# A change to a kernel

A Trainium2 kernel in Tile for eight cores. Each change is traced through the code before it is run; then its result is given, and at the end why.

## The inputs

From the reference program:

~~~python
kernel_name = 'mk_adaln_d2_jaxref_r8_30acf8'
~~~

The reference program's inputs, by name, type and shape, before any split over the cores:

~~~text
L0_attn_x: bfloat16 [4, 512, 256]
L0_attn_Wq: bfloat16 [256, 256]
L0_attn_Wk: bfloat16 [256, 256]
L0_attn_Wv: bfloat16 [256, 256]
L0_attn_Wo: bfloat16 [256, 256]
L0_attn_bo: bfloat16 [256]
L0_ffn_w_gate: bfloat16 [1024, 256]
L0_ffn_w_up: bfloat16 [1024, 256]
L0_ffn_w_down: bfloat16 [256, 1024]
L0_c: bfloat16 [4, 256]
L0_wmod: bfloat16 [256, 1536]
L1_attn_Wq: bfloat16 [1024, 256]
L1_attn_Wkv: bfloat16 [2048, 256]
L1_attn_q_scale: bfloat16 [128]
L1_attn_k_scale: bfloat16 [128]
L1_attn_Wg: bfloat16 [8, 256]
L1_attn_bg: bfloat16 [8]
L1_attn_Wo: bfloat16 [256, 1024]
L1_ffn_router_w: bfloat16 [8, 256]
L1_ffn_gate_up_proj: bfloat16 [8, 256, 1024]
L1_ffn_down_proj: bfloat16 [8, 512, 256]
L1_ffn_shared_gate_w: bfloat16 [256, 512]
L1_ffn_shared_up_w: bfloat16 [256, 512]
L1_ffn_shared_down_w: bfloat16 [512, 256]
L1_c: bfloat16 [4, 256]
L1_wmod: bfloat16 [256, 1536]
~~~

## The kernel

This version passes the check below. Parts that the changes do not touch are left out, as marked.

~~~python
from contextlib import ExitStack
import numpy as np
import ml_dtypes
from concourse import bass, mybir
from concourse.libnrt import (
    PhysicalAddress,
    get_dma_mask_from_physical,
    logical_to_physical_core_id,
)
from concourse.kernels.custom_comms.operand import DstId, remote_transfer
from concourse.kernels.custom_comms.mesh import tile_mesh_allgather_device
BF = mybir.dt.bfloat16
F32 = mybir.dt.float32
F32R = mybir.dt.float32r
HF = mybir.dt.float16
AF = mybir.ActivationFunctionType
ALU = mybir.AluOpType
AX = mybir.AxisListType
ET = mybir.EngineType
NEG = -1e30
I32 = mybir.dt.int32
GROUPS = [list(range(8))]
def input_shard_spec():
    ab = ("core_a", "core_b")
    return {
        "L0_attn_x": (ab, None, None),
        "L0_c": (ab, None),
        "L1_c": (ab, None),
        "L0_attn_Wq": (None, "hbm"),
        "L0_attn_Wk": (None, "hbm"),
        "L0_attn_Wv": (None, "hbm"),
    }
def _split3(v):
    bf = ml_dtypes.bfloat16
    v = v.astype(np.float32)
    a = v.astype(bf)
    r = v - a.astype(np.float32)
    b = r.astype(bf)
    c = (r - b.astype(np.float32)).astype(bf)
    return a, b, c
def _const_tables():
    bf = ml_dtypes.bfloat16
    i = np.arange(128)[:, None]
    j = np.arange(128)[None, :]
    wide = np.arange(256)[None, :]
    base = np.zeros((128, 896), np.float32)
    base[:, 0:128] = np.eye(128)
    base[:, 128:256] = np.where(j <= i, 0.0, NEG)
    win = np.where((wide >= i) & (wide <= i + 64), 0.0, NEG)
    base[:, 256:512] = win
    base[:, 768:896] = np.eye(128) * 0.0078125
    tab_a = np.stack([base, base])
    tab_a[0, :, 512:768] = np.where(wide >= 64, win, NEG)
    tab_a[1, :, 512:768] = win
    tab_b = np.zeros((2, 32, 1152), bf)
    pos = np.arange(512).astype(np.float32)
    for par in range(2):
# ... lines 58 to 63 left out
        tab_b[par, 24, 0:512] = 1
    return tab_a.astype(bf), tab_b
def kernel(tc, ins, outs):
    nc = tc.nc
# ... lines 68 to 77 left out
    with (
        tc.sbuf_pool(name="work", bufs=1) as S,
        tc.sbuf_pool(name="rot", bufs=2) as R,
    ):
        pools = {}
        def bank(nm, shape=(128, 512), dt=F32, tag="b"):
            return pools[tag].tile(list(shape), dt, name=nm, tag=tag)
        mid = bank
        stack = ExitStack()
        def phase(nm, **bufs):
            stack.close()
            for tag, n in bufs.items():
                pools[tag] = stack.enter_context(tc.psum_pool(name="p" + tag + nm, bufs=n))
        phase("a", b=2, t=1, o=1, f=2)
        x4 = S.tile([128, 4, 256], BF, name="x4", tag="tg2a")
# ... lines 93 to 97 left out
        c2 = S.tile([128, 2, 2], BF, name="c2")
        nc.scalar.dma_start(out=c2[:, 0, :], in_=ins["L0_c"][0, :].rearrange("(p t) -> p t", t=2))
        nc.scalar.dma_start(out=c2[:, 1, :], in_=ins["L1_c"][0, :].rearrange("(p t) -> p t", t=2))
        idall = S.tile([128, 130], F32, name="id32")
        id32 = idall[:, 0:128]
        wm0a = S.tile([128, 2, 512], BF, name="wm0a")
        wm0b = S.tile([128, 2, 1024], BF, name="wm0b", tag="tgva")
        wm1 = S.tile([128, 2, 1536], BF, name="wm1", tag="tg12a")
        def wm(L, t, m):
            if L:
                return wm1[:, t, 256 * m : 256 * m + 256]
            if m < 2:
                return wm0a[:, t, 256 * m : 256 * m + 256]
            return wm0b[:, t, 256 * m - 512 : 256 * m - 256]
        wm0 = ins["L0_wmod"][:, :].rearrange("(p t) f -> p t f", t=2)
        nc.sync.dma_start(out=wm0a[:], in_=wm0[:, :, 0:512])
        wqkv = S.tile([128, 3, 2, 128], BF, name="wqkv")
# ... lines 115 to 117 left out
        cb = S.tile([32, 1152], BF, name="cb", tag="tg3b")
        nc.sync.dma_start(out=cb[:], in_=cb_d[bass.ds(par, 1), :, :].rearrange("o p f -> p (o f)"))
        ca = S.tile([128, 896], BF, name="ca")
        nc.sync.dma_start(out=ca[:], in_=ca_d[bass.ds(par, 1), :, :].rearrange("o p f -> p (o f)"))
        nc.sync.dma_start(out=wm0b[:], in_=wm0[:, :, 512:1536])
        wo0 = S.tile([128, 2, 256], BF, name="wo0")
        nc.sync.dma_start(out=wo0[:], in_=ins["L0_attn_Wo"][:, :].rearrange("(s p) f -> p s f", s=2))
        bo = S.tile([128, 256], BF, name="bo")
        nc.sync.dma_start(out=bo[:], in_=ins["L0_attn_bo"][:].unsqueeze(0).to_broadcast([128, 256]))
        xw = S.tile([128, 3, 256], BF, name="xw")
# ... lines 128 to 132 left out
        gu_n = S.tile([128, 2, 4, 2, 256], BF, name="gu_n", tag="tg8a")
        for i, nm in enumerate(("L0_ffn_w_gate", "L0_ffn_w_up")):
            nc.sync.dma_start(out=gu_n[:, i], in_=ins[nm][:, :].rearrange("(k p t) d -> p k t d", p=128, t=2))
        wd_n = S.tile([128, 2, 1024], BF, name="wd_n", tag="tg4a")
        nc.sync.dma_start(out=wd_n[:], in_=ins["L0_ffn_w_down"][:, :].rearrange("(t p) h -> p t h", p=128))
        qkv_n = S.tile([128, 24, 256], BF, name="qkv_n", tag="tg12b")
        nc.sync.dma_start(out=qkv_n[:, 0:8], in_=ins["L1_attn_Wq"][:, :].rearrange("(h p) d -> p h d", p=128))
        nc.sync.dma_start(out=qkv_n[:, 8:24], in_=ins["L1_attn_Wkv"][:, :].rearrange("(h p) d -> p h d", p=128))
        wo_n = S.tile([128, 2, 1024], BF, name="wo_n", tag="tg4b")
        nc.sync.dma_start(out=wo_n[:], in_=ins["L1_attn_Wo"][:, :].rearrange("(t p) m -> p t m", p=128))
        rg_n = S.tile([16, 256], BF, name="rg_n")
        nc.sync.dma_start(out=rg_n[0:8, :], in_=ins["L1_attn_Wg"][:, :])
        nc.sync.dma_start(out=rg_n[8:16, :], in_=ins["L1_ffn_router_w"][:, :])
        bg = S.tile([128, 8], BF, name="bg")
        nc.sync.dma_start(out=bg[:], in_=ins["L1_attn_bg"][:].unsqueeze(0).to_broadcast([128, 8]))
        qks = S.tile([128, 2], BF, name="qks")
# ... lines 149 to 152 left out
        def load_expert(e):
            nc.sync.dma_start(
                out=egl[e // 6][:, e % 6], in_=ins["L1_ffn_gate_up_proj"][e].rearrange("(p t) f -> p t f", t=2)
            )
            nc.sync.dma_start(
                out=edl[e // 4][:, e % 4], in_=ins["L1_ffn_down_proj"][e].rearrange("(j p) f -> p j f", p=128)
            )
        egl[0] = S.tile([128, 6, 2, 1024], BF, name="egu0")
        edl[0] = S.tile([128, 4, 4, 256], BF, name="edn0")
# ... lines 162 to 167 left out
        mhalf = S.tile([128, 8], F32, name="mhalf")
        nc.vector.memset(mhalf[:], -0.5)
        mone = S.tile([128, 4], F32, name="mone")
        nc.gpsimd.memset(mone[:], -1.0)
        ones_b = S.tile([128, 128], BF, name="ones_b")
        nc.vector.memset(ones_b[:], 1.0)
        ones_r = S.tile([128, 2], F32R, name="ones_r")
        nc.vector.memset(ones_r[:].bitcast(F32), 1.0)
        modc, gat, rgat, scol = [None, None], [None, None], [None, None], [None, None]
        def silu_col(L):
            th = S.tile([128, 2], F32, name=f"th{L}")
            nc.scalar.activation(th[:], c2[:, L, :], AF.Tanh, scale=0.5)
            sc = S.tile([128, 2], F32, name=f"sc{L}")
            nc.vector.scalar_tensor_tensor(sc[:], th[:], 1.0, c2[:, L, :], ALU.add, ALU.mult)
            scb = S.tile([128, 2], HF, name=f"scb{L}")
            nc.vector.tensor_scalar(scb[:], sc[:], 0.5, None, ALU.mult)
            scol[L] = scb
        def modulation(L, m0, m1):
# ... lines 186 to 198 left out
            def evac():
                nc.vector.tensor_copy(mc[:, m0:m1].rearrange("p a b -> p (a b)"), pc[:, 0 : 2 * n])
                for m in range(m0, m1):
                    if m in (1, 4):
                        eng = nc.vector if m1 == 2 else nc.gpsimd
                        eng.tensor_scalar(mc[:, m, :], mc[:, m, :], 1.0, None, ALU.add)
                if m1 == 6 and L == 0:
                    gate_cols(L)
            return evac
        gmt = [None, None]
        def gate_cols(L):
            g = modc[L][:].rearrange("p (a b) c -> p a b c", b=3)[:, :, 2, :]
            gm = S.tile([128, 2, 2, 2], F32, name=f"gm{L}")
            gmt[L] = gm
            hi = S.tile([128, 2, 2], F32, name=f"ghi{L}")
            lo = S.tile([128, 2, 2], F32, name=f"glo{L}")
            sg = S.tile([128, 2, 2], F32, name=f"gsgn{L}")
            P = nc.gpsimd
# ... lines 217 to 225 left out
            gd = nc.dram_tensor(f"gate_rows{L}", [4, 256], F32)
# ... lines 227 to 230 left out
            gt = S.tile([128, 2, 2, 256], F32, name=f"gt{L}")
# ... lines 232 to 236 left out
        for L in range(2):
            modc[L] = S.tile([128, 6, 2], F32, name=f"mc{L}")
        def rsqrt(out, x, nm, shape):
            t1 = S.tile(shape, F32, name=nm + "t1")
            t2 = S.tile(shape, F32, name=nm + "t2")
            V = nc.vector
            steps = [
                lambda: V.tensor_scalar(out.bitcast(I32), x.bitcast(I32), -0.5, float(0x5F3759DF), ALU.mult, ALU.add)
            ]
            for _ in range(2):
                steps.append(lambda: V.scalar_tensor_tensor(t1[:], out, -0.5, out, ALU.mult, ALU.mult))
                steps.append(lambda: V.tensor_tensor(t2[:], t1[:], x, ALU.mult))
                steps.append(lambda: V.scalar_tensor_tensor(out, t2[:], 1.5, out, ALU.add, ALU.mult))
            return steps
        def layernorm_T(nm, tiles, emit, cols, pair=False, wide=False, after_stats=None, before_emit=None):
            n = len(tiles)
            st = S.tile([128, n, 6], F32, name=nm + "st")
            mv = S.tile([128, n, 2], F32, name=nm + "mv")
# ... lines 255 to 261 left out
            ve = S.tile([128, n], F32, name=nm + "ve")
            nc.vector.tensor_scalar(ve[:], mv[:, :, 1], 1e-5, None, ALU.add)
            rs = S.tile([128, n], F32, name=nm + "rs")
            nc.gpsimd.tensor_tensor(rs[:], ve[:], mhalf[:, 0:n], ALU.pow)
            nmr = S.tile([128, n], F32, name=nm + "nmr")
            nc.vector.scalar_tensor_tensor(nmr[:], mv[:, :, 0], -1.0, rs[:], ALU.mult, ALU.mult)
            total = sum(P for _, P in tiles)
            if pair:
                pts = [mid(nm + "pt", (128, 512))]
            else:
                pts = [bank(nm + "pt", tag="f" if wide else "b") for _ in range(2)]
            for i, (ap, P) in enumerate(tiles):
                xn = R.tile([128, 256], BF if pair else F32, name=nm + "xn", tag="xn", bufs=3)
# ... lines 275 to 282 left out
                dst = slice(cols[i], cols[i] + P)
                if pair:
                    nc.tensor.transpose(pts[0][:, dst], xn[0:P, :].bitcast(F32), id32[0:P, 0:P])
                else:
# ... lines 287 to 289 left out
            if before_emit:
                before_emit()
            if pair:
                pv = pts[0][:, 0:total].bitcast(BF).rearrange("p (t u) -> p t u", u=2)
                emit(0, pv[:, :, 0])
# ... lines 295 to 298 left out
        def mod_dve(out, src, mc, s_i, c_i, two):
            nc.vector.tensor_scalar(
                out, src, mc[:, c_i, two : two + 1], mc[:, s_i, two : two + 1], ALU.mult, ALU.add
            )
        def mod_act(out, src, mc, s_i, c_i, two):
            nc.scalar.activation(
                out, src, AF.Identity, bias=mc[:, s_i, two : two + 1], scale=mc[:, c_i, two : two + 1]
            )
        def mod_into(hT, mc, s_i, c_i):
            def emit(two, src):
                n = src.shape[-1]
                (mod_dve, mod_act)[two](hT[:, two, 0:n], src, mc, s_i, c_i, two)
            return emit
        hT = S.tile([128, 2, 2, 512], BF, name="hT", tag="tg_woT")
        h32 = [None, None]
        def emit_a0(two, src):
            h32[two] = R.tile([128, 512], F32, name="h32", tag="r2k", bufs=6)
            if two == 0:
                mod_dve(h32[0][:], src, modc[0], 0, 1, two)
                return
            mod_act(h32[1][:], src, modc[0], 0, 1, two)
            nc.scalar.copy(hT[:, 0, 0, :], h32[0][:])
            nc.vector.tensor_copy(hT[:, 0, 1, :], h32[1][:])
            nc.vector.tensor_tensor(hT[:, 1, 0, :], h32[0][:], hT[:, 0, 0, :], ALU.subtract)
            nc.gpsimd.tensor_tensor(hT[:, 1, 1, :], h32[1][:], hT[:, 0, 1, :], ALU.subtract)
            silu_col(1)
        wz = S.tile([128, 512], BF, name="wz")
        nc.vector.memset(wz[:], 0.0)
        def warm_pe(n, tag="b"):
            pwm = bank("pwm", tag=tag)
            for k in range(n):
                nc.tensor.matmul(pwm[:], ones_b[:], wz[:], start=True, stop=True, skip_group_check=True)
        wpad = S.tile([128, 2, 2, 8, 64], BF, name="wpad", tag="tg2c")
        nc.vector.memset(wpad[:], 0.0)
# ... lines 333 to 335 left out
        def a0_after():
            silu_col(0)
            for qk in range(2):
                for two in range(2):
                    src = wqkv[:, qk, two, :].rearrange("p (l d) -> p l d", d=16)
                    nc.scalar.activation(
                        wpad[:, qk, two, :, 0:48].rearrange("p l (r d) -> p l r d", d=16),
                        src.unsqueeze(2).to_broadcast([128, 8, 3, 16]), AF.Copy, scale=1.0 if qk else 0.25,
                    )
        def a0_before():
            modulation(0, 0, 2)()
        layernorm_T(
            "a0", [(x4[:, t, :], 128) for t in range(4)], emit_a0, [0, 128, 256, 384], wide=True,
            after_stats=a0_after, before_emit=a0_before,
        )
        QK = S.tile([128, 4, 2, 512], BF, name="QK", tag="tgQK")
        warm_pe(5)
        def proj_pair(p):
            pq = [None, None]
            for qk in (1, 0):
# ... lines 356 to 364 left out
                sel = 640 + 128 * p if qk else 512
                nc.tensor.matmul(pq[qk][:], cb[0:32, sel : sel + 128], cb[0:32, 0:512], start=False, stop=True)
            for qk in (1, 0):
                hi = R.tile([128, 512], BF, name="hi", tag="hi", bufs=2)
# ... lines 369 to 372 left out
        vhl = S.tile([128, 4, 8, 33], BF, name="vhl", tag="tgsgu")
        nc.gpsimd.memset(vhl[:, :, :, 32:33], 1.0)
        def proj_v():
            pv_ = bank("pv", (128, 4, 128), tag="f")
            for t in range(4):
                for two in range(2):
                    for hl in range(2):
                        nc.tensor.matmul(
                            pv_[:, t, :], hT[:, hl, two, 128 * t : 128 * t + 128], wqkv[:, 2, two, :],
                            start=(two == 0 and hl == 0), stop=(two == 1 and hl == 1),
                        )
            pvv = pv_[:].rearrange("p t (l d) -> p t l d", d=16)
            nc.scalar.copy(vhl[:, :, :, 0:16], pvv)
            nc.vector.tensor_tensor(vhl[:, :, :, 16:32], pvv, vhl[:, :, :, 0:16], ALU.subtract)
        fill = []
        pools["ftag"] = "f"
        def pair_T(nm, blocks, n):
            out = S.tile([128, n, 2, 128], BF, name=nm, tag="tg_" + nm)
            def group(b0):
                m = min(4, n - b0)
                pt = bank("ptw", (128, 4, 2, 128), BF, tag=pools["ftag"])
                for b in range(m):
                    src = blocks[b0 + b].rearrange("p (q u) -> p q u", u=2)
                    for two in range(2):
                        nc.tensor.transpose(pt[:, b, two, :], src[:, :, two], idb)
                copy = nc.scalar.copy
                return lambda: copy(out[:, b0 : b0 + m], pt[:, 0:m])
            for b0 in range(0, n, 4):
                fill.append(lambda b0=b0: group(b0))
            return out
        guT = pair_T("guT", [gu_n[:, i, k, t, :] for i in range(2) for k in range(4) for t in range(2)], 16)
        wdT = pair_T("wdT", [wd_n[:, t, 256 * k : 256 * k + 256] for k in range(4) for t in range(2)], 8)
        early, fill = fill, []
        qkvT = pair_T("qkvT", [qkv_n[:, h, :] for h in range(24)], 24)
        woT = S.tile([128, 8, 256], BF, name="woT", tag="tg_woT")
        def wo_fill(t):
            pt = bank("ptwo", (128, 8, 128), BF, tag=pools["ftag"])
            for h in range(8):
                nc.tensor.transpose(pt[:, h, :], wo_n[:, t, 128 * h : 128 * h + 128], idb)
            return lambda: nc.scalar.copy(woT[:, :, 128 * t : 128 * t + 128], pt[:])
        fill.append(lambda: wo_fill(0))
        fill.append(lambda: wo_fill(1))
        rgT = S.tile([128, 16, 2], BF, name="rgT")
        def rg_fill():
            prg = bank("prg", (128, 16), tag="f")
            nc.tensor.transpose(prg[:, 0:16], rg_n[:, :].bitcast(F32), id32[0:16, 0:16])
            return lambda: nc.vector.tensor_copy(rgT[:].rearrange("p a b -> p (a b)").bitcast(F32), prg[:, 0:16])
        late, g = fill, early
        fill = [lambda: modulation(0, 2, 6)] + g + [lambda: modulation(1, 0, 6), rg_fill]
        ctxp = S.tile([128, 576, 2], BF, name="ctxp")
        nc.gpsimd.memset(ctxp[:, 0:64, :], 0.0)
# ... lines 424 to 426 left out
        def stage_scores(u):
# ... lines 428 to 431 left out
            for b in range(2):
                nc.tensor.matmul(
                    ps[:, half * b : half * b + half, q0 : q0 + 128], idb,
                    causal.unsqueeze(1).to_broadcast([128, half, 128]), start=True, stop=False, skip_group_check=True,
                )
            for i in range(half):
                for b in range(2):
                    l = hl[half * b + i]
                    o = 64 * (l % 2)
                    nc.tensor.matmul(
                        ps[:, half * b + i, 0:n], QK[o : o + 64, l // 2, 0, q0 : q0 + 128], QK[o : o + 64, l // 2, 1, 0:n],
                        start=False, stop=True, tile_position=(o, 0), skip_group_check=True,
                    )
            nm = R.tile([128, 4], F32, name="nm", tag="nm", bufs=3)
            nc.vector.tensor_reduce(nm[:, 0:nh], ps[:, :, 0:n], AX.X, ALU.max, negate=True)
            st_nm[u] = nm
            st_p[u] = R.tile([128, 1024], HF, name="P", tag="r2k", bufs=6)
            return ps
        def stage_exp(u, ps):
            qt, hl = units[u]
            n = 128 * (qt + 1)
            for i in range(len(hl)):
                nc.scalar.activation(
                    st_p[u][:, n * i : n * i + n], ps[:, i, 0:n], AF.Exp, bias=st_nm[u][:, i : i + 1]
                )
        def stage_transpose(u):
            qt, hl = units[u]
            nb = (qt + 1) * len(hl)
            pt = pools["t"].tile([128, 8, 128], HF, name="pt", tag="t")
            pT = R.tile([128, 8, 128], HF, name="pTa", tag="r2k", bufs=6)
            for b in range(nb):
                nc.tensor.transpose(pt[:, b, :], st_p[u][:, 128 * b : 128 * b + 128], idh)
            nc.vector.tensor_copy(pT[:, 0:nb], pt[:, 0:nb])
            st_pt[u] = pT
        def stage_pv(u):
# ... lines 467 to 469 left out
            if first:
                st_po[qt] = pools["o"].tile([128, 8, 33], F32, name="po", tag="o")
            po = st_po[qt]
            for i, l in enumerate(hl):
                for kt in range(nk):
                    nc.tensor.matmul(
                        po[:, l, :], st_pt[u][:, i * nk + kt, :], vhl[:, kt, l, :],
                        start=(first and i == 0 and kt == 0), stop=(kt == nk - 1), skip_group_check=True,
                    )
            if 7 not in hl:
                return []
            cx = R.tile([128, 8, 16], F32, name="cx", tag="cx")
            def divide():
                ri = R.tile([128, 8], F32, name="ri", tag="ri")
                nc.vector.reciprocal(ri[:], po[:, :, 32])
                ct = R.tile([128, 8, 32], F32, name="ct", tag="ct")
                nc.vector.tensor_tensor(
                    ct[:], po[:, :, 0:32], ri[:].unsqueeze(2).to_broadcast([128, 8, 32]), ALU.mult
                )
                nc.vector.tensor_tensor(cx[:], ct[:, :, 0:16], ct[:, :, 16:32], ALU.add)
            c0 = 64 + 128 * qt
            pcx = []
            def turn():
                pcx.append(bank("pcx", (128, 128), tag="f"))
                nc.tensor.transpose(pcx[0][:], cx[:].rearrange("p a b -> p (a b)"), id32)
            def store():
                nc.scalar.copy(ctxp[:, c0 : c0 + 128, 0], pcx[0][:])
                nc.vector.tensor_tensor(
                    ctxp[:, c0 : c0 + 128, 1], pcx[0][:], ctxp[:, c0 : c0 + 128, 0], ALU.subtract
                )
            divide()
            return [turn, store]
        TT = [(0, 128, 64), (1, 128, 192), (2, 64, 0)]
        x1 = S.tile([128, 3, 256], F32, name="x1", tag="tgx1")
        tmpx = S.tile([128, 256], F32, name="tmpx", tag="tgbog")
        xb = S.tile([128, 3, 256], F32, name="xb", tag="tg3")
        def add_base(psum_ap, base_ap, P):
            nc.tensor.matmul(psum_ap, id32[0:P, 0:P], base_ap, start=True, stop=False, skip_group_check=True)
        nu = len(units)
        proj_pair(0)
# ... lines 510 to 513 left out
        for k in range(nu + 2):
# ... lines 515 to 531 left out
            if k >= 2:
                for f in [q.pop(0) for q in fin if q]:
                    f()
                fin.append(stage_pv(k - 2))
            if evac:
                evac()
# ... lines 538 to 544 left out
        for i, P, _ in TT:
            nc.tensor.matmul(
                pyx[0:P, 256 * i : 256 * i + 256], id32[0:P, 0:P], xb[0:P, i, :],
                start=(i != 1), stop=False, skip_group_check=True,
            )
        while fill:
# ... lines 551 to 554 left out
        junk = S.tile([128, 4], F32, name="junk")
        nc.scalar.activation(junk[0:64, 0:1], mhalf[0:64, 0:1], AF.Silu)
        ctxr = S.tile([128, 2, 320, 2], BF, name="ctxr")
        with tc.collective(replica_groups=GROUPS, shared_outs=[ctxr[:]], sems=1, stream="pair") as cc:
            for arm in tc.SwitchCoreId([ET.Pool]):
                me = arm.logical % 8
                base = arm.logical - me
                sp = me % 2
                transfers, taken = [], 0
                for r in (me, me ^ 1):
                    ph = logical_to_physical_core_id(base + r, arm.node_id_4, trn_type="TRN2")
                    free = get_dma_mask_from_physical(arm.pa.phys, ph) & ~taken
                    mine = [e for e in range(16) if free >> e & 1][:8]
# ... lines 568 to 570 left out
                    o = 256 * (r % 2)
                    transfers.append(
                        remote_transfer(
                            dst_ids=[DstId(rid=pa.rid, pnc=pa.pnc)],
# ... lines 575 to 583 left out
        for i, P, c0 in TT:
            py = pyx[:, 256 * i : 256 * i + 256]
            for s in range(2):
                for hl in range(2):
                    nc.tensor.matmul(
                        py[0:P, :], ctxr[:, s, c0 : c0 + P, hl], wo0[:, s, :],
                        start=False, stop=(s == 1 and hl == 1), skip_group_check=True,
                    )
        for i, P, c0 in TT:
# ... lines 593 to 600 left out
        x1g = S.tile([128, 3, 256], F32, name="x1g", tag="tg3")
# ... lines 602 to 607 left out
        sgu = S.tile([128, 2, 2, 512], BF, name="sgu", tag="tgsgu")
        nc.sync.dma_start(out=sgu[:, 0], in_=ins["L1_ffn_shared_gate_w"][:, :].rearrange("(p t) f -> p t f", t=2))
        nc.sync.dma_start(out=sgu[:, 1], in_=ins["L1_ffn_shared_up_w"][:, :].rearrange("(p t) f -> p t f", t=2))
        sdn = S.tile([128, 4, 256], BF, name="sdn", tag="tg2a")
        nc.sync.dma_start(out=sdn[:], in_=ins["L1_ffn_shared_down_w"][:, :].rearrange("(j p) f -> p j f", p=128))
        egl[1] = S.tile([128, 2, 2, 1024], BF, name="egu1", tag="tgQK")
        edl[1] = S.tile([128, 4, 4, 256], BF, name="edn1", tag="tg8a")
        for e in range(4, 8):
            load_expert(e)
        COLS = [0, 128, 256]
        h2T = S.tile([128, 2, 320], BF, name="h2T")
        def base_f0():
            for i, P, _ in TT:
                nc.tensor.matmul(
                    pyl[i][0:P, :], id32[0:P, 0:P], x1g[0:P, i, :], start=(i != 1), stop=False, skip_group_check=True
                )
        layernorm_T("f0", [(x1[0:P, i, :], P) for i, P, _ in TT], mod_into(h2T, modc[0], 3, 4), COLS, pair=True, after_stats=lambda: warm_pe(2), before_emit=base_f0)
        gT = S.tile([128, 8, 320], BF, name="gT", tag="tg5a")
        for j in range(8):
            pg_ = mid("pg_", (128, 320))
            pu_ = mid("pu_", (128, 320))
            for i, pp in enumerate((pg_, pu_)):
                for two in range(2):
# ... lines 631 to 633 left out
            si = R.tile([128, 320], BF, name="si", tag="si", bufs=2)
            nc.scalar.activation(si[:], pg_[:], AF.Silu)
            nc.vector.tensor_tensor(gT[:, j, :], pu_[:], si[:], ALU.mult)
        nc.scalar.activation(junk[:, 1:2], gT[:, 7, 0:1], AF.Exp)
        x2 = S.tile([128, 3, 256], F32, name="x2", tag="tg3b")
        for f in wo_evac:
            f()
        for i, P, _ in TT:
            py = pyl[i]
            for j in range(8):
                for t in range(2):
                    nc.tensor.matmul(
                        py[0:P, 128 * t : 128 * t + 128],
                        gT[:, j, COLS[i] : COLS[i] + P],
                        wdT[:, 2 * (j // 2) + t, j % 2, :],
                        start=False, stop=(j == 7), skip_group_check=True,
                    )
            nc.vector.tensor_tensor(x2[0:P, i, :], py[0:P, :], gat[0][0:P, 1, :], ALU.mult)
        h3T = S.tile([128, 2, 384], HF, name="h3T", tag="tg2c")
        nc.gpsimd.memset(h3T[:, :, 320:384], 0.0)
        layernorm_T("a1", [(x2[0:P, i, :], P) for i, P, _ in TT], mod_into(h3T, modc[1], 0, 1), [64, 192, 0], after_stats=lambda: warm_pe(12))
        man.enter_context(tc.manual_schedule(engines={ET.PE, ET.Activation, ET.DVE}))
        x2g = S.tile([128, 2, 256], F32, name="x2g", tag="tgx1")
        for i in range(2):
            nc.gpsimd.tensor_tensor(x2g[:, i, :], x2[:, i, :], rgat[1][:, 0, :], ALU.mult)
        qT = S.tile([128, 8, 256], HF, name="qT", tag="tg4a")
        kT = S.tile([128, 8, 384], HF, name="kT", tag="tg12a")
        sqk = S.tile([128, 1], F32, name="sqk")
        nc.gpsimd.tensor_tensor(sqk[:], qks[:, 0:1], qks[:, 1:2], ALU.mult)
        ksq = S.tile([128, 3, 8, 128], F32, name="ksq", tag="tg12b")
        nk01 = S.tile([128, 2, 8], F32, name="nk01")
        rk01 = S.tile([128, 2, 8], F32, name="rk01")
        nk2 = S.tile([128, 8], F32, name="nk2")
        rk2 = S.tile([128, 8], F32, name="rk2")
        nq = S.tile([128, 2, 8], F32, name="nq")
        rq8 = S.tile([128, 2, 8], F32, name="rq8")
        va = S.tile([128, 3, 8, 128], HF, name="va", tag="tgva")
        def project(nm, w0, kt):
            pk = [bank(nm) for _ in range(2)]
            for hb in range(2):
                for two in range(2):
                    nc.tensor.matmul(
                        pk[hb][:],
                        h3T[:, two, 128 * kt : 128 * kt + 128],
                        qkvT[:, w0 + 4 * hb : w0 + 4 + 4 * hb, two, :],
                        start=(two == 0), stop=(two == 1),
                    )
            return [x[:].rearrange("p (h d) -> p h d", d=128) for x in pk]
        pkl = {}
        def k_square(kt):
            P = 64 if kt == 2 else 128
            pkl[kt] = project("pk", 8, kt)
            for hb in range(2):
                sl = ksq[0:P, kt, 4 * hb : 4 * hb + 4]
                nc.scalar.activation(sl, pkl[kt][hb][0:P], AF.Square)
        def k_sums(kt):
            P = 64 if kt == 2 else 128
            for hb in range(2):
                sl = ksq[0:P, kt, 4 * hb : 4 * hb + 4]
                if kt < 2:
                    nc.vector.tensor_reduce(nk01[:, kt, 4 * hb : 4 * hb + 4], sl, AX.X, ALU.add)
                else:
                    nc.vector.tensor_reduce(nk2[0:P, 4 * hb : 4 * hb + 4], sl, AX.X, ALU.add)
        def k_normal(kt):
            P = 64 if kt == 2 else 128
            kn = R.tile([128, 8, 128], HF, name="kn", tag="r2k", bufs=6)
            pt = []
            def half(hb):
                r = rk01[:, kt, 4 * hb : 4 * hb + 4] if kt < 2 else rk2[0:P, 4 * hb : 4 * hb + 4]
                nc.vector.tensor_tensor(
                    kn[0:P, 4 * hb : 4 * hb + 4], pkl[kt][hb][0:P],
                    r.unsqueeze(2).to_broadcast([P, 4, 128]), ALU.mult,
                )
                if not pt:
                    pt.append(bank("ptk", (128, 8, 128), HF))
                for h in range(4 * hb, 4 * hb + 4):
                    nc.tensor.transpose(pt[0][:, h, 0:P], kn[0:P, h, :], idh[0:P, 0:P])
                if hb == 1:
                    nc.scalar.copy(kT[:, :, 128 * kt : 128 * kt + P], pt[0][:, :, 0:P])
            return [lambda: half(0), lambda: half(1)]
        def v_tile(kt):
            pv = project("pvb", 16, kt)
            for hb in range(2):
                nc.scalar.copy(va[:, kt, 4 * hb : 4 * hb + 4], pv[hb])
        pssl = []
        def q_pair(h0):
# ... lines 720 to 726 left out
            sq = R.tile([128, 2, 256], F32R, name="sq", tag="r2k", bufs=6)
            nc.scalar.activation(sq[:], pq[:], AF.Square)
            dst = qT[:, h0 : h0 + 2, :]
            if h0 >= 4:
                nc.scalar.activation(dst, pq[:], AF.Copy, scale=sqk[:, 0:1])
                return sq, None
            return sq, lambda: nc.vector.tensor_scalar(dst, pq[:], sqk[:, 0:1], None, ALU.mult)
        def q_sums(h0, sq):
            if not pssl:
                pssl.append(bank("pss", (128, 2, 8, 2)))
            for h2 in range(2):
                for i in range(2):
                    nc.tensor.matmul(
                        pssl[0][:, i, h0 + h2, :], sq[:, h2, 128 * i : 128 * i + 128], ones_r[:],
                        start=True, stop=True, skip_group_check=True,
                    )
        def interleave(a, b):
            a, b = list(a), list(b)
            while a or b:
                for z in (a, b):
                    if z:
                        z.pop(0)()
        V = nc.vector
# ... lines 750 to 754 left out
        for h0 in (0, 2):
            sq, ev = q_pair(h0)
            sqs.append(sq)
            qe.append(ev)
        V.tensor_scalar(nk01[:], nk01[:], 1e-24, None, ALU.max)
        st = rsqrt(rk01[:], nk01[:], "rk01", [128, 2, 8])
        interleave(st[:3], qe)
        q_sums(0, sqs[0])
        for h0 in (4, 6):
            sqs.append(q_pair(h0)[0])
        for f in st[3:]:
            f()
        for i in (1, 2, 3):
            q_sums(2 * i, sqs[i])
        st = [lambda: V.tensor_scalar(nq[:], pssl[0][:, :, :, 0], 1.0 / 64, 1e-24 / 64, ALU.mult, ALU.max)]
        st += rsqrt(rq8[:], nq[:], "rq8", [128, 2, 8])
        kn0 = k_normal(0) + k_normal(1)
        kn0[0]()
        kn0[1]()
        interleave(st, kn0[2:])
        gsig = S.tile([128, 2, 8], F32, name="gsig")
        def out_gates():
            pgt = mid("pgt", (128, 2, 8))
            for i in range(2):
                for two in range(2):
                    nc.tensor.matmul(
                        pgt[:, i, :], h3T[:, two, 64 + 128 * i : 192 + 128 * i], rgT[:, 0:8, two],
                        start=(two == 0), stop=(two == 1), skip_group_check=True,
                    )
            gz = S.tile([128, 2, 8], F32, name="gz")
            nc.vector.tensor_tensor(gz[:], pgt[:], bg[:].unsqueeze(1).to_broadcast([128, 2, 8]), ALU.add)
            nc.scalar.activation(gsig[:], gz[:], AF.Tanh, scale=0.5)
            nc.vector.tensor_scalar(gsig[:], gsig[:], 1.0, 0.5, ALU.add, ALU.mult)
        x3 = S.tile([128, 2, 256], F32, name="x3", tag="tg3")
        asum = S.tile([128, 2, 8], F32, name="asum")
        pa, oT, st_pt1 = [None, None], [None, None], {}
        for i in range(2):
            pa[i] = R.tile([128, 8, 256], HF, name="pa", tag="pT", bufs=2)
            nc.gpsimd.memset(pa[i][:, :, 192:256], 0.0)
        def a_scores(u):
            i, hp = divmod(u, 4)
            k0, h0 = 128 * i, 2 * hp
            ps = bank("ps1", (128, 2, 192))
            nc.tensor.matmul(
                ps[:], idb, mask1[i][:, 0:192].unsqueeze(1).to_broadcast([128, 2, 192]),
                start=True, stop=False, skip_group_check=True,
            )
            for hq in range(2):
                nc.tensor.matmul(
                    ps[:, hq, :], qT[:, h0 + hq, k0 : k0 + 128], kT[:, h0 + hq, k0 : k0 + 192],
                    start=False, stop=True, skip_group_check=True,
                )
            nm = R.tile([128, 2], F32, name="nm1", tag="nm1", bufs=3)
            nc.vector.tensor_reduce(nm[:], ps[:], AX.X, ALU.max, negate=True)
            nb = R.tile([128, 2], F32, name="nb1", tag="nb1", bufs=3)
            nc.vector.tensor_tensor(nb[:], nm[:], rq8[:, i, h0 : h0 + 2], ALU.mult)
            return ps, nb
        def a_exp(u, ps, nb):
            i, hp = divmod(u, 4)
            h0 = 2 * hp
            for hq in range(2):
                nc.scalar.activation(
                    pa[i][:, h0 + hq, 0:192], ps[:, hq, :], AF.Exp,
                    bias=nb[:, hq : hq + 1], scale=rq8[:, i, h0 + hq : h0 + hq + 1],
                    accum_out=asum[:, i, h0 + hq : h0 + hq + 1],
                )
        def a_norm(u):
            i, hp = divmod(u, 4)
            h0 = 2 * hp
            rr = R.tile([128, 2], F32, name="rr1", tag="rr1", bufs=3)
            nc.vector.reciprocal(rr[:], asum[:, i, h0 : h0 + 2])
            nc.vector.tensor_tensor(rr[:], rr[:], gsig[:, i, h0 : h0 + 2], ALU.mult)
            for hq in range(2):
                dst = pa[i][:, h0 + hq, 0:192]
                eng = nc.vector if hq or u > 5 else nc.gpsimd
                eng.tensor_scalar(dst, dst, rr[:, hq : hq + 1], None, ALU.mult)
        def a_transpose(u):
            i, hp = divmod(u, 4)
            pt = bank("pt1", (128, 2, 2, 128), HF)
            for hq in range(2):
                for ch in range(2):
                    nc.tensor.transpose(
                        pt[:, hq, ch, :], pa[i][:, 2 * hp + hq, 128 * ch : 128 * ch + 128], idh
                    )
            pT = R.tile([128, 2, 2, 128], HF, name="pT1", tag="r2k", bufs=6)
            nc.vector.tensor_copy(pT[:], pt[:])
            st_pt1[u] = pT
        pyl = []
        def a_out(u):
            i, hp = divmod(u, 4)
            for h in (2 * hp, 2 * hp + 1):
                nc.tensor.matmul(
                    pyl[i][:], oT[i][:, h, :], woT[:, h, :], start=False, stop=(h == 7), skip_group_check=True
                )
            if hp == 3:
                nc.vector.tensor_tensor(x3[:, i, :], pyl[i][:], gat[1][:, 0, :], ALU.mult)
        def a_pv(u):
            i, hp = divmod(u, 4)
            pT = st_pt1[u]
            if hp == 0:
                oT[i] = R.tile([128, 8, 128], HF, name="oT", tag="r2k", bufs=6)
                pyl.append(bank("py3", (128, 256)))
                add_base(pyl[i][:], x2g[:, i, :], 128)
            po = bank("po1", (128, 2, 128))
            for hq in range(2):
                for ch in range(2):
                    nc.tensor.matmul(
                        po[:, hq, :], va[:, i + ch, 2 * hp + hq, :], pT[:, hq, ch, :],
                        start=(hq == 0 and ch == 0), stop=(ch == 1), skip_group_check=True,
                    )
            nc.scalar.copy(oT[i][:, 2 * hp : 2 * hp + 2, :], po[:])
        st_a = {0: a_scores(0)}
        out_gates()
        rt32 = S.tile([128, 2, 8], F32, name="rt32")
        nc.gpsimd.tensor_copy(rt32[:], rgT[:, 8:16, :].rearrange("p e u -> p u e"))
        hs2 = S.tile([128, 2, 4, 128], BF, name="hs2", tag="tgx1")
        msk2 = S.tile([128, 2, 8, 128], BF, name="msk2", tag="tg4b")
        xe2 = S.tile([128, 2, 8, 2, 128], HF, name="xe2", tag="tg_guT")
        he2 = S.tile([128, 3, 8, 128], BF, name="he2", tag="tg12b")
        he1 = S.tile([128, 5, 8, 128], BF, name="he1", tag="tg12c")
        ob = S.tile([128, 2, 256], BF, name="ob", tag="tgbog")
        x3g = S.tile([128, 2, 256], F32, name="x3g", tag="tgx3g")
        allo = S.tile([128, 2, 8, 256], BF, name="allo", tag="tg_qkvT")
        ov = outs[0][:, :, :].rearrange("b s f -> (b s) f").rearrange("(r t p) f -> t p r f", p=128, t=2)
        h4l, hF, rt = {}, {}, {}
        ln = {}
        def norm_a(i):
            st = S.tile([128, 6], F32, name=f"f1st{i}")
            mv = S.tile([128, 2], F32, name=f"f1mv{i}")
            ve = S.tile([128, 1], F32, name=f"f1ve{i}")
            rs = S.tile([128, 1], F32, name=f"f1rs{i}")
            nc.vector.bn_stats(st[:], x3[:, i, :])
            nc.vector.bn_aggr(mv[:], st[:])
            nc.vector.tensor_scalar(ve[:], mv[:, 1:2], 1e-5, None, ALU.add)
            nc.gpsimd.tensor_tensor(rs[:], ve[:], mhalf[:, 0:1], ALU.pow)
            nc.gpsimd.tensor_tensor(x3g[:, i, :], x3[:, i, :], rgat[1][:, 1, :], ALU.mult)
            ln[i] = mv, rs
        def norm_b(i):
            mv, rs = ln[i]
            h4T = S.tile([128, 2, 128], HF, name=f"h4T{i}")
            h4F = S.tile([128, 2, 128], F32, name=f"h4F{i}")
            h4l[i], hF[i] = h4T, h4F
            xn = R.tile([128, 256], F32, name="f1xn", tag="xn", bufs=3)
            nc.vector.tensor_scalar(xn[:], x3[:, i, :], mv[:, 0:1], rs[:, 0:1], ALU.subtract, ALU.mult)
            xv = xn[:].rearrange("p (q u) -> p q u", u=2)
            pts = [bank("f1pt", (128, 128)) for _ in range(2)]
            for two in range(2):
                nc.tensor.transpose(pts[two][:], xv[:, :, two], id32)
            mod_dve(h4F[:, 0, :], pts[0][:], modc[1], 3, 4, 0)
            mod_act(h4F[:, 1, :], pts[1][:], modc[1], 3, 4, 1)
            nc.scalar.copy(h4T[:, 1, :], h4F[:, 1, :])
            nc.gpsimd.tensor_copy(h4T[:, 0, :], h4F[:, 0, :])
        def router(i):
            h4T, h4F = h4l[i], hF[i]
            plg = mid("plg", (128, 8))
            for two in range(2):
                nc.tensor.matmul(plg[:], h4F[:, two, :], rt32[:, two, :], start=(two == 0), stop=(two == 1))
            lg = S.tile([128, 8], F32, name=f"lg{i}")
            nc.vector.tensor_copy(lg[:], plg[:])
            mx = S.tile([128, 1], F32, name=f"mx{i}")
            nc.vector.tensor_reduce(mx[:], lg[:], AX.X, ALU.max)
            sgm = S.tile([128, 1], F32, name=f"sgm{i}")
            nc.scalar.activation(sgm[:], mx[:], AF.Tanh, scale=0.5)
            eq = S.tile([128, 8], F32, name=f"eq{i}")
            nc.vector.tensor_scalar(eq[:], lg[:], mx[:, 0:1], None, ALU.is_equal)
            cum = S.tile([128, 8], F32, name=f"cum{i}")
            nc.vector.tensor_tensor_scan(cum[:], eq[:], eq[:], 0.0, ALU.add, ALU.bypass)
            oh = S.tile([128, 8], BF, name=f"oh{i}")
            nc.vector.scalar_tensor_tensor(oh[:], cum[:], 1.0, eq[:], ALU.is_le, ALU.mult)
            sg16 = S.tile([128, 1], HF, name=f"sg16{i}")
            nc.vector.tensor_scalar(sg16[:], sgm[:], 1.0, 0.5, ALU.add, ALU.mult)
            rt[i] = oh, sg16
        def masks(i):
            h4T = h4l[i]
            oh, sg16 = rt[i]
            psc = mid("psc", (128, 128))
            nc.tensor.matmul(psc[:], sg16[:, 0:1].to_broadcast([128, 128]), idh, start=True, stop=True)
            xs = S.tile([128, 2, 128], HF, name=f"xs{i}")
            nc.vector.tensor_tensor(
                xs[:], psc[:].unsqueeze(1).to_broadcast([128, 2, 128]), h4T[:], ALU.mult
            )
            msk, xe = msk2[:, i], xe2[:, i]
            for q in range(2):
                pmk = mid("pmk", (128, 4, 128))
                for e in range(4):
                    nc.tensor.matmul(
                        pmk[:, e, :], oh[:, 4 * q + e : 4 * q + e + 1].to_broadcast([128, 128]), idb,
                        start=True, stop=True,
                    )
                m4 = msk[:, 4 * q : 4 * q + 4]
                nc.scalar.copy(m4, pmk[:])
                for two in range(2):
                    nc.vector.tensor_tensor(
                        xe[:, 4 * q : 4 * q + 4, two, :], xs[:, two, :].unsqueeze(1).to_broadcast([128, 4, 128]), m4,
                        ALU.mult,
                    )
        hs, pym = {}, {}
        def shared(i):
            h4T = h4l[i]
            hs[i] = hs2[:, i]
            for j in range(4):
                pgs = mid("pgs", (128, 2, 128))
                for g in range(2):
                    for two in range(2):
                        nc.tensor.matmul(
                            pgs[:, g, :], sgu[:, g, two, 128 * j : 128 * j + 128], h4T[:, two, :],
                            start=(two == 0), stop=(two == 1), skip_group_check=True,
                        )
                si = R.tile([128, 128], BF, name="sis", tag="si", bufs=2)
                nc.scalar.activation(si[:], pgs[:, 0, :], AF.Silu)
                nc.vector.tensor_tensor(hs[i][:, j, :], pgs[:, 1, :], si[:], ALU.mult)
        def base(i):
            pym[i] = mid("py4", (128, 256))
            add_base(pym[i][:], x3g[:, i, :], 128)
        def shared_down(i):
            for j in range(4):
                nc.tensor.matmul(
                    pym[i][:], hs[i][:, j, :], sdn[:, j, :], start=False, stop=False, skip_group_check=True
                )
        def main(i, between=()):
            between = list(between)
            msk, xe, py = msk2[:, i], xe2[:, i], pym[i]
            he = [he2[:, 0], he2[:, 1], he2[:, 2], he1[:, 0]] if i == 0 else [he1[:, 1 + j] for j in range(4)]
            for j in range(4):
                pge = mid("pge", (128, 2, 128))
                for g in range(2):
                    for e in range(8):
                        for two in range(2):
                            f0 = 512 * g + 128 * j
                            nc.tensor.matmul(
                                pge[:, g, :], egl[e // 6][:, e % 6, two, f0 : f0 + 128], xe[:, e, two, :],
                                start=(e == 0 and two == 0), stop=(e == 7 and two == 1), skip_group_check=True,
                            )
                si = R.tile([128, 128], BF, name="sie", tag="si", bufs=2)
                nc.scalar.activation(si[:], pge[:, 0, :], AF.Silu)
                hr = R.tile([128, 128], BF, name="hr", tag="hr", bufs=2)
                nc.vector.tensor_tensor(hr[:], pge[:, 1, :], si[:], ALU.mult)
                nc.vector.tensor_tensor(he[j], hr[:].unsqueeze(1).to_broadcast([128, 8, 128]), msk, ALU.mult)
                if between:
                    between.pop(0)()
                if j > 0:
                    down(i, j - 1, py, he)
            down(i, 3, py, he)
            nc.vector.tensor_tensor(ob[:, i, :], py[:], gat[1][:, 1, :], ALU.mult)
            tile_mesh_allgather_device(
                tc, allo[:, i], ob[:, i, :], "R p f -> S p R f", replica_groups=GROUPS, stream=f"out{i}"
            )
            nc.sync.dma_start(out=ov[i], in_=allo[:, i])
        def down(i, j, py, he):
            for e in range(8):
                nc.tensor.matmul(
                    py[:], he[j][:, e, :], edl[e // 4][:, e % 4, j, :],
                    start=False, stop=(j == 3 and e == 7), skip_group_check=True,
                )
        for u in range(12):
            if u + 1 < 8:
                st_a[u + 1] = a_scores(u + 1)
            if u < 8:
                a_exp(u, *st_a[u])
            if u < 2:
                v_tile(u)
            if u == 1:
                k_square(2)
                k_sums(2)
                nc.gpsimd.tensor_scalar(nk2[0:64], nk2[0:64], 1e-24, None, ALU.max)
                nc.gpsimd.tensor_tensor(rk2[0:64], nk2[0:64], mhalf[0:64], ALU.pow)
            if u == 2:
                for f in k_normal(2):
                    f()
                v_tile(2)
            if 0 <= u - 1 < 8:
                a_norm(u - 1)
            if 0 <= u - 2 < 8:
                a_transpose(u - 2)
            if 0 <= u - 3 < 8:
                a_pv(u - 3)
            if 0 <= u - 4 < 8:
                a_out(u - 4)
            if u == 8:
                norm_a(0)
            if u == 9:
                norm_b(0)
            if u == 10:
                router(0)
            if u == 11:
                norm_a(1)
        nc.scalar.activation(junk[:, 2:3], hF[0][:, 1, 0:1], AF.Silu)
        masks(0)
        base(0)
        shared(0)
        norm_b(1)
        shared_down(0)
        main(0, [lambda: router(1), lambda: masks(1), lambda: (base(1), shared(1)), lambda: shared_down(1)])
        main(1)
        man.close()
        stack.close()
~~~

## The check

Each version is built for the chip and then run in the instruction-level simulator with its race detector on. The run must end, and the outputs must be finite and agree with the reference within bounds. A version can fail by a data race, a semaphore race, a deadlock, NaN or inf, wrong values, a read of memory that it has not written, or a refusal by the build. The simulator fills memory that was never written with NaN and refuses most reads of bytes that still belong to an earlier tile. Tile gives a tile its slot at its first write; tiles of one tag take their slots in the order in which the code first writes them, while other ready work may be reordered; a deadlock over slots is found when the kernel is built.

## Change 1, to the kernel above

~~~diff
--- before.py
+++ after.py
@@ -952,17 +952,25 @@
         def shared(i):
             h4T = h4l[i]
             hs[i] = hs2[:, i]
-            for j in range(4):
-                pgs = mid("pgs", (128, 2, 128))
-                for g in range(2):
-                    for two in range(2):
-                        nc.tensor.matmul(
-                            pgs[:, g, :], sgu[:, g, two, 128 * j : 128 * j + 128], h4T[:, two, :],
-                            start=(two == 0), stop=(two == 1), skip_group_check=True,
-                        )
-                si = R.tile([128, 128], BF, name="sis", tag="si", bufs=2)
-                nc.scalar.activation(si[:], pgs[:, 0, :], AF.Silu)
-                nc.vector.tensor_tensor(hs[i][:, j, :], pgs[:, 1, :], si[:], ALU.mult)
+            todo = []
+            def pair(jj):
+                pgs = mid("pgs", (128, 2, 2, 128))
+                for j in range(2):
+                    f0 = 128 * (2 * jj + j)
+                    for g in range(2):
+                        for two in range(2):
+                            nc.tensor.matmul(
+                                pgs[:, j, g, :], sgu[:, g, two, f0 : f0 + 128], h4T[:, two, :],
+                                start=(two == 0), stop=(two == 1), skip_group_check=True,
+                            )
+                si = R.tile([128, 2, 128], BF, name="sis", tag="si", bufs=2)
+                nc.scalar.activation(si[:], pgs[:, :, 0, :], AF.Silu)
+                todo.append(
+                    lambda: nc.vector.tensor_tensor(hs[i][:, 2 * jj : 2 * jj + 2, :], pgs[:, :, 1, :], si[:], ALU.mult)
+                )
+            pair(0)
+            pair(1)
+            return todo
         def base(i):
             pym[i] = mid("py4", (128, 256))
             add_base(pym[i][:], x3g[:, i, :], 128)
@@ -1030,21 +1038,30 @@
                 a_pv(u - 3)
             if 0 <= u - 4 < 8:
                 a_out(u - 4)
-            if u == 8:
+            if u == 7:
                 norm_a(0)
             if u == 9:
                 norm_b(0)
             if u == 10:
                 router(0)
-            if u == 11:
-                norm_a(1)
-        nc.scalar.activation(junk[:, 2:3], hF[0][:, 1, 0:1], AF.Silu)
+                nc.scalar.activation(junk[:, 2:3], hF[0][:, 1, 0:1], AF.Silu)
+                base(0)
+                todo = shared(0)
         masks(0)
-        base(0)
-        shared(0)
-        norm_b(1)
-        shared_down(0)
-        main(0, [lambda: router(1), lambda: masks(1), lambda: (base(1), shared(1)), lambda: shared_down(1)])
+        norm_a(1)
+        def step0():
+            norm_b(1)
+            for f in todo:
+                f()
+            router(1)
+        def step1():
+            shared_down(0)
+            masks(1)
+        def step2():
+            base(1)
+            for f in shared(1):
+                f()
+        main(0, [step0, step1, step2, lambda: shared_down(1)])
         main(1)
         man.close()
         stack.close()
~~~

### Trace

1. The hunks, in order.
 - Hunk 1 rewrites `shared`. Four `pgs` tiles of (128, 2, 128) become two of (128, 2, 2, 128). Four `sis` tiles become two of [128, 2, 128], still under `tag="si", bufs=2`. The Vector multiplies into `hs[i]` become lambdas, returned in `todo`.
 - Hunk 2, loop part: `norm_a(0)` moves from u=8 to u=7. The `junk` Silu, `base(0)` and `shared(0)` move into u=10. `norm_a(1)` moves from u=11 to after `masks(0)`.
 - Hunk 2, tail: `norm_b(1)`, the run of `todo` and `router(1)` go into `step0`. `shared_down(0)` and `masks(1)` go into `step1`. `base(1)` and `shared(1)` with its multiplies go into `step2`. `shared_down(1)` stays fourth.
 - Touched: PSUM tag "b", rotating tag "si" and tile `hs2` (tag tgx1). No semaphore is named by hand.

2. The new `pgs` shape. 2 x 2 x 128 fp32 is 512 values, 2048 bytes, exactly one bank. Each `pgs[:, j, g, :]` is a 128-column group, with `start=(two == 0)` and `stop=(two == 1)`. Does a later group's start damage an earlier one in the same bank? The Trainium skill's PSUM page says that `first_mm` clears the bits over the bank and leaves the data. The (j, g) groups run one after another, each finished before the next starts, so no later accumulation needs the cleared bits. The sums survive.

3. Operands of the new instructions. `nc.scalar.activation(si[:], pgs[:, :, 0, :], AF.Silu)` reads (128, 2, 128) and writes the same shape to SBUF. The multiply takes one PSUM input, `pgs[:, :, 1, :]`, and one SBUF input, and writes `hs[i][:, 2*jj : 2*jj+2, :]`, also (128, 2, 128). With jj = 0 and 1 it covers indices 0 to 3 of `hs2[:, i]`. One PSUM input is what the PSUM page allows a VectorE instruction. Legal.

4. Late binding of the lambdas. `jj`, `pgs` and `si` are locals of each `pair` call, and `i` and `todo` belong to each `shared` call. So each lambda keeps its own tiles. The outer `todo` is assigned at u=10 from `shared(0)`. `step2` iterates over the return of `shared(1)` directly, and nothing overwrites the outer name. Correct.

5. `norm_a(0)` at u=7. It reads `x3[:, 0, :]`, which `a_out` writes when `hp == 3`, with i=0, so u'=3. In trip u=7, `a_out(u - 4)` is `a_out(3)`, and it stands above the `if u == 7`. The write comes before the read. `norm_a(1)` needs `a_out(7)`, run at u=11, and now follows the loop. Its consumer `norm_b(1)` is later still. Both hold.

6. The u=10 reads. `hF[0]` and `h4l[0]` are set in `norm_b(0)` at u=9. `x3g[:, 0]` comes from `norm_a(0)` at u=7. `base(0)` opens the `py4` bank with `start=True` through `add_base`. `shared_down(0)` in step1 and then `down(0, 0)` accumulate there with `start=False`. `step1` runs at j=1 before `down(i, j - 1)`. Written before read throughout.

7. PSUM slots. After u=10, `py4` and two `pgs` are held until `step0`. Beside them, `py3` of i=1 lives until `a_out(7)`. `masks(0)` takes `psc` and `pmk` in turn, main j=0 takes `pge`, and `norm_b(1)` takes two `f1pt`. A tight moment is three held plus two `f1pt`, and perhaps `pge`. The number of "b" banks in this phase is in lines left out, so this is not settled. Earlier printed code holds four `pk` banks together with `pss` and `ptk`, six at once, because `pkl[0]` and `pkl[1]` both stay open for `kn0`. Five or six therefore fits the evidence.

8. The "si" slots. Question: can tag "si", with two slots, carry what is now live? The first trips by hand:
 - u=10, `pair(0)`: Silu writes sis0, which takes one slot. Its only reader is lambda 0 in `todo`.
 - u=10, `pair(1)`: Silu writes sis1, which takes the other slot. Its only reader is lambda 1 in `todo`.
 - Earlier "si" tiles, from the `gT` loop, have their multiplies long before, so both slots were free to be taken.
 - `masks(0)` and `norm_a(1)` neither read nor release "si".
 - `main(0)`, j=0: `si = R.tile([128, 128], BF, name="sie", tag="si", bufs=2)`, then `nc.scalar.activation(si[:], pge[:, 0, :], AF.Silu)`. This first write needs a third slot.

9. When is a slot freed? sis0 is freed by lambda 0, which runs in `step0`. `step0` is reached by `between.pop(0)()`, after these two lines of the same trip: `nc.vector.tensor_tensor(hr[:], pge[:, 1, :], si[:], ALU.mult)` and the multiply into `he[j]`. So on the Vector queue the order as written is hr(j=0), he[0], the copies and statistics of `norm_b(1)`, lambda 0, lambda 1.
 - ScalarE: the sie Silu waits for a slot, hence for lambda 0.
 - VectorE: hr(j=0) waits for the sie Silu, and lambda 0 stands behind hr.
 The cycle is sie Silu → lambda 0 → hr → sie Silu.

10. Could the scheduler lift lambda 0 ahead of hr? Its operands, sis0 and pgs0, are ready early, so free reordering would break the cycle. But this stretch lies inside `man.enter_context(tc.manual_schedule(engines={ET.PE, ET.Activation, ET.DVE}))`, closed only by `man.close()` at the end. By its name and engine list, this fixes Vector, Scalar and PE work to the written order. The VectorE queue is strict FIFO in the PSUM page's words, so an instruction stuck at the head holds lambda 0 back. The cycle stands.

11. The old form, to see why the count was harmless: each `sis` was read by the multiply in its own j trip, so at most two were open and none stayed open into `main`. The new one leaves both open across another allocation of the tag.

12. Remaining places. `step2`: `pair(0)` and `pair(1)` of `shared(1)` take the slots after hr of j=2 in written order, and the lambdas run directly after, before sie of j=3. That one would be sound. `hs2` is first written in `step0`; its tag partner `x2g` is last read in `a_pv(4)` at u=7, long before. The new si tile is 512 bytes against 640 for the [128, 320] BF tile of the same tag, so there is no growth.

13. Weighing. The only fault found is the third "si" tile needed before either open one can be released. It does not depend on timing, given the manual order. A slot deadlock is found at build, ahead of any value or race. The one reservation is how strictly `manual_schedule` pins the Vector order. The forecast is a deadlock over tag "si" between the j=0 Silu of `main(0)` and the deferred multiplies.

Verdict before the run: it deadlocks (chance of passing: 5 in 100).

### Result

The version deadlocked.

~~~text
concourse.bass_interp.DeadlockException: Deadlock detected!
Tile sie_2338 (needed by I-2339, InstActivation from kernel.py::997) is waiting for a slot of tag 'si' of pool 'rot' (bufs=2); all of that tag's slots are held by sis_2260, sis_2271.
If the tiles on a line above must be live at the same time, raise bufs= for their tag or give some of them another tag.
Core 0, ins I-2341, InstTensorTensor from kernel.py::999 deadlocked waiting for instruction I-2339, InstActivation from kernel.py::997 to complete in instruction I-2341
Core 0, ins I-2342, InstTensorTensor from kernel.py::1000 deadlocked waiting for instruction I-2341, InstTensorTensor from kernel.py::999 to complete in instruction I-2342
Core 0, ins I-2346, InstTensorScalarPtr from kernel.py::898 deadlocked waiting for instruction I-2342, InstTensorTensor from kernel.py::1000 to start in instruction I-2346
Core 0, ins I-2349, InstMatmult from kernel.py::902 deadlocked waiting for instruction I-2346, InstTensorScalarPtr from kernel.py::898 to complete in instruction I-2349
Core 0, ins I-2350, InstMatmult from kernel.py::902 deadlocked waiting for instruction I-2346, InstTensorScalarPtr from kernel.py::898 to complete in instruction I-2350
Core 0, ins I-2350, InstMatmult from kernel.py::902 deadlocked waiting for instruction I-2349, InstMatmult from kernel.py::902 to start in instruction I-2350
Core 0, ins I-2351, InstTensorScalarPtr from kernel.py::300 deadlocked waiting for instruction I-2349, InstMatmult from kernel.py::902 to complete in instruction I-2351
Core 0, ins I-2351, InstTensorScalarPtr from kernel.py::300 deadlocked waiting for instruction I-2346, InstTensorScalarPtr from kernel.py::898 to start in instruction I-2351
Core 0, ins I-2352, InstActivation from kernel.py::304 deadlocked waiting for instruction I-2350, InstMatmult from kernel.py::902 to complete in instruction I-2352
Core 0, ins I-2352, InstActivation from kernels/tile_own_
~~~

## Trying a fix

Steps 8 to 10 found this fault: `sie_2338`, needed by I-2339, is the third `si` tile; `sis_2260` and `sis_2271` hold both slots, and I-2341 is the `hr` multiply ahead of their readers. The deferred pair can take slots outside `si`; tag `r2k` has six and no later user.

~~~diff
--- before.py
+++ after.py
@@ -964,5 +964,5 @@
                                 start=(two == 0), stop=(two == 1), skip_group_check=True,
                             )
-                si = R.tile([128, 2, 128], BF, name="sis", tag="si", bufs=2)
+                si = R.tile([128, 2, 128], BF, name="sis", tag="r2k", bufs=6)
                 nc.scalar.activation(si[:], pgs[:, :, 0, :], AF.Silu)
                 todo.append(
~~~

With `sis` in `r2k`, the `sie` Silu no longer waits for the deferred multiplies. At u=10 the last `pT1` tiles have been read and only `oT[1]` stays live, so six slots suffice; 512 bytes fit the existing 2048-byte slots. The remaining risk is tag "b": `py4`, two `pgs`, two `f1pt` and a `pge` make at most six banks, likely available. Chance of passing: 88 in 100.

The patched version passed the check.

The run confirms the cure: the cycle is gone and the outputs agree, though the patched version was not run on a chip. The deferred multiplies stay deferred and no order is added between them and `main`; the two tiles now share the `r2k` rotation. Whether the "b" banks suffice rested on left-out lines, and the pass bears it out. The same line serves `shared(1)`, so no other place needs mending.

## Why change 1 failed

A tile needs a free slot of its tag at its first write, and a slot comes free only after the last use of the tile in it. The first half is in the check's text, and the message names the two tiles that still hold the slots. Before the change each `sis` multiply was issued in its own `j` trip, ahead of the next tile of tag `si`, so no slot depended on an instruction behind a waiting one in the fixed Vector order.

On a chip. The build stops while the instructions are being ordered, so no program exists and nothing reaches a chip.

The trace in hindsight. Steps 8 to 10 decided it; the "to start" edges of the message settle the doubt over how strictly `manual_schedule` orders DVE.

Step 7 is false in "six at once": the transposes that first write `ptk` read `kn`, which the last reader of `pkl[0][0]` writes, so that bank can be free by then and the count needs only five there: three `pk`, `pss` and `ptk`. The step also ends the holding of `py4` at `step0`, but `py4` stays open until the `ob` multiply at the end of `main(0)`. The step's slot total rested on left-out bank numbers; the patched version shows that the banks suffice.

Step 9 is false in "the copies and statistics of `norm_b(1)`": its Vector work is the `xn` operation and `mod_dve`, its copies are on ScalarE and GPSIMD, and the statistics are in `norm_a`. None of these slips touches the cycle.

To carry over. When a change defers the reader of a rotating tile past another allocation of the same tag, count the tiles left open at each first write against bufs, and check whether the freeing instruction stands, in a fixed engine order, behind the one that waits or behind one that depends on it, as lambda 0 stands behind `hr` here.
